# A change to a kernel

A Trainium2 kernel in Tile. Each change is traced through the code before it is run; then its result is given, and at the end why.

## The reference

~~~python
import numpy as np
import jax
import jax.numpy as jnp
def _softmax(x, axis=-1):
    return jax.nn.softmax(x, axis=axis)
def _gelu(x):
    return jax.nn.gelu(x, approximate=True)
def _silu(x):
    return jax.nn.silu(x)
def _sigmoid(x):
    return jax.nn.sigmoid(x)
def _layernorm(x, axis=-1, eps=1e-05):
    m = jnp.mean(x, axis=axis, keepdims=True)
    v = jnp.var(x, axis=axis, keepdims=True)
    return (x - m) / jnp.sqrt(v + eps)
def _scatter_add(tgt, idx, src, axis=0):
    return tgt.at[idx].add(src)
def _segment_sum(src, seg, n):
    return jax.ops.segment_sum(src, seg, n)
kernel_name = 'mk_prb_d1_jaxref_r2_e63069'
def setup_inputs(seed: int=0):
    np.random.seed(seed)
    _w = jnp.asarray
    def _L0_attn_setup():
        import jax, jax.numpy as jnp
        import numpy as np
        B, N, DM, H = (1, 1024, 512, 16)
        CURV = 1.0
        key = jax.random.key(seed)
        ks = jax.random.split(key, 5)
        s = 1.0 / np.sqrt(DM)
        x = jax.random.normal(ks[0], (B, N, DM), dtype=jnp.float32)
        Wq = jax.random.uniform(ks[1], (DM, DM), jnp.float32, -s, s)
        Wk = jax.random.uniform(ks[2], (DM, DM), jnp.float32, -s, s)
        Wv = jax.random.uniform(ks[3], (DM, DM), jnp.float32, -s, s)
        Wo = jax.random.uniform(ks[4], (DM, DM), jnp.float32, -s, s)
        return {'x': x, 'Wq': Wq, 'Wk': Wk, 'Wv': Wv, 'Wo': Wo}
    _L0_attn_in = _L0_attn_setup()
    def _L0_ffn_setup():
        import jax, jax.numpy as jnp
        import numpy as np
        INT4_QMAX = 7.0
        def simulate_quantize_int4(w):
            scale = jnp.max(jnp.abs(w)) / INT4_QMAX
            q = jnp.clip(jnp.round(w / scale), -8.0, 7.0)
            return q * scale
        key = jax.random.key(seed)
        k_x, k_w, k_bias, k_a, k_b = jax.random.split(key, 5)
        d_in, features, rank = (512, 512, 16)
        x = jax.random.normal(k_x, (4, 4096, d_in), dtype=jnp.float32)
        kernel = jax.random.normal(k_w, (d_in, features), dtype=jnp.float32)
        bias = jax.random.normal(k_bias, (features,), dtype=jnp.float32)
        a = jax.random.normal(k_a, (d_in, rank), dtype=jnp.float32) * (1.0 / np.sqrt(d_in))
        b = jax.random.normal(k_b, (rank, features), dtype=jnp.float32) * 0.01
        return {'x': x, 'kernel': kernel, 'bias': bias, 'a': a, 'b': b}
    _L0_ffn_in = _L0_ffn_setup()
    _d = {'L0_attn_x': _L0_attn_in['x'], 'L0_attn_Wq': _L0_attn_in['Wq'], 'L0_attn_Wk': _L0_attn_in['Wk'], 'L0_attn_Wv': _L0_attn_in['Wv'], 'L0_attn_Wo': _L0_attn_in['Wo'], 'L0_ffn_kernel': _L0_ffn_in['kernel'], 'L0_ffn_bias': _L0_ffn_in['bias'], 'L0_ffn_a': _L0_ffn_in['a'], 'L0_ffn_b': _L0_ffn_in['b']}
    _x0 = _d['L0_attn_x']
    _d['L0_attn_x'] = jax.random.normal(jax.random.fold_in(jax.random.key(seed), 1), (8, 1024, 512), dtype=_x0.dtype)
    del _x0
    return _d
def reference(L0_attn_x, L0_attn_Wq, L0_attn_Wk, L0_attn_Wv, L0_attn_Wo, L0_ffn_kernel, L0_ffn_bias, L0_ffn_a, L0_ffn_b):
    def _L0_attn_ref(x, Wq, Wk, Wv, Wo):
        import jax, jax.numpy as jnp
        import numpy as np
        B, N, DM, H = (1, 1024, 512, 16)
        CURV = 1.0
        b, n, d = x.shape
        hd = d // H
        def split_heads(t):
            return t.reshape(b, n, H, hd).transpose(0, 2, 1, 3)
        q = split_heads(x @ Wq.T)
        k = split_heads(x @ Wk.T)
        v = split_heads(x @ Wv.T)
        q_norm_sq = jnp.sum(q * q, axis=-1, keepdims=True)
        k_norm_sq = jnp.sum(k * k, axis=-1)[:, :, None, :]
        qk = jnp.einsum('bhnd,bhmd->bhnm', q, k)
        diff_sq = jnp.maximum(q_norm_sq + k_norm_sq - 2.0 * qk, 0.0)
        denom = jnp.maximum((1.0 - CURV * q_norm_sq) * (1.0 - CURV * k_norm_sq), 1e-06)
        cosh_arg = jnp.maximum(1.0 + 2.0 * CURV * diff_sq / denom, 1.0)
        distance = jnp.where(cosh_arg > 1.0, jnp.arccosh(jnp.maximum(cosh_arg, 1.0 + 1e-12)), 0.0)
        attn = jax.nn.softmax(-distance, axis=-1)
        out = jnp.einsum('bhnm,bhmd->bhnd', attn, v)
        out = out.transpose(0, 2, 1, 3).reshape(b, n, d)
        return out @ Wo.T
    def _L0_ffn_ref(x, kernel, bias, a, b):
        import jax, jax.numpy as jnp
        import numpy as np
        INT4_QMAX = 7.0
        def simulate_quantize_int4(w):
            scale = jnp.max(jnp.abs(w)) / INT4_QMAX
            q = jnp.clip(jnp.round(w / scale), -8.0, 7.0)
            return q * scale
        w = simulate_quantize_int4(kernel)
        y = jnp.einsum('bsd,df->bsf', x, w) + bias
        lora = jnp.einsum('bsr,rf->bsf', jnp.einsum('bsd,dr->bsr', x, a), b)
        return y + lora
    x = L0_attn_x
    xn = _layernorm(x, axis=-1)
    x = x + _L0_attn_ref(xn, L0_attn_Wq, L0_attn_Wk, L0_attn_Wv, L0_attn_Wo) + _L0_ffn_ref(xn, L0_ffn_kernel, L0_ffn_bias, L0_ffn_a, L0_ffn_b)
    return x
_drawn_inputs = setup_inputs
def setup_inputs(seed=0):
    import zlib
    import numpy as np
    out = dict(_drawn_inputs(seed))
    spreads = {}
    factors = {'L0_attn_Wq': 8.0,
     'L0_attn_Wk': 8.0,
     'L0_attn_Wv': 8.0,
     'L0_attn_Wo': 8.0,
     'L0_ffn_a': 8.0,
     'L0_ffn_b': 8.0}
    for name, (base, spread) in spreads.items():
        noise = np.random.default_rng([zlib.crc32(name.encode()), seed]).standard_normal(out[name].shape)
        drawn = base * np.exp(spread * noise) if base else spread * noise
        out[name] = jnp.asarray(drawn.astype(out[name].dtype))
    for name, factor in factors.items():
        out[name] = (out[name] * factor).astype(out[name].dtype)
    return out
~~~

## The kernel

This version passes the check below. Parts that the changes do not touch are left out, as marked.

~~~python
import math
from collections import deque
import concourse.bass as bass
import concourse.tile as tile
from concourse import mybir
from concourse._compat import with_exitstack
from concourse.masks import make_identity
F32 = mybir.dt.float32
I32 = mybir.dt.int32
F32R = mybir.dt.float32r
AF = mybir.ActivationFunctionType
ALU = mybir.AluOpType
AX = mybir.AxisListType
P = 128
HD = 32
N = 1024
HALF = 512
KT = 8
D = 512
DC = 4
LN_EPS = 1e-5
ROUND = 12582912.0
SQRT_SET = 3
LN_EXP_SET = 6
TINY = 1e-15
DENOM_MIN = 1e-6
V_SHIFT = 16
# ... lines 28 to 36 stand in the diff
def load_act_set(nc, which):
    nc.scalar.add_instruction(
        mybir.InstLoadActFuncSet(
            name=nc.get_next_instruction_name(),
            engine=mybir.EngineType.Activation,
            ins=[],
# ... lines 43 to 46 left out
class Fast:
    def __init__(self, ctx, tc, x, WqT, WkT, WvT, WoT, Wf, bias, laT, lb, out, least):
        self.tc, self.nc = tc, tc.nc
        self.x, self.out, self.least = x, out, least
        self.W = dict(q=WqT, k=WkT, v=WvT, o=WoT, f=Wf)
        self.bias, self.laT, self.lb = bias, laT, lb
        self.B = x.shape[0] // N
        self.const = ctx.enter_context(tc.tile_pool(name="const", bufs=1))
        self.pool = ctx.enter_context(tc.tile_pool(name="work", bufs=1))
        self.dram = ctx.enter_context(tc.tile_pool(name="dram", bufs=2, space=bass.MemoryType.DRAM))
        self.ps = ctx.enter_context(tc.tile_pool(name="ps", bufs=1, space=bass.MemoryType.PSUM))
        self.uid = 0
        self.events = {}
        self.now = -200
        self.prologue = True
        self.flip = 0
        self.stalls = 0
    def t(self, shape, tag, bufs=1, pool=None):
        self.uid += 1
        return (pool or self.pool).tile(shape, F32, tag=tag, name=f"{tag}_{self.uid}", bufs=bufs)
    def m(self, shape):
# ... lines 68 to 79 stand in the diff
        self.after(step - self.now, f, *args)
    def dma(self, steps, dst, src):
        self.after(steps, lambda: self.nc.sync.dma_start(dst, src))
    def setup(self):
        nc = self.nc
        self.ident = self.const.tile([P, P], F32, tag="ident", name="ident")
        make_identity(nc, self.ident)
        self.head_sum = self.const.tile([P, HD], F32, tag="head_sum", name="head_sum")
        nc.gpsimd.memset(self.head_sum, 0.0)
        for h in range(4):
            nc.gpsimd.memset(self.head_sum[h * HD : (h + 1) * HD, 8 * h : 8 * h + 1], 1.0)
        self.ones = self.const.tile([P, P], F32, tag="ones", name="ones")
        nc.gpsimd.memset(self.ones, 1.0)
# ... lines 93 to 106 left out
    def split_weight(self, which, scratch, layout):
# ... lines 108 to 110 left out
        src = self.W[which].rearrange("(c p) o -> p c o", p=P)
# ... lines 112 to 117 left out
        for i, part in enumerate((hi, w)):
            layout(scratch, i, part)
    def quantise(self, wf):
# ... lines 121 to 127 left out
        row = self.m([1, P])
# ... lines 129 to 148 left out
    def weights_qk(self):
        nc, dram = self.nc, self.dram
        self.wqk_d = dram.tile([DC, P, 2, 2, DC, P], F32, tag="wqk_d", name="wqk_d", bufs=1)
        for i, which in enumerate("qk"):
            def layout(d, j, part, i=i):
                for g in range(DC):
                    nc.sync.dma_start(d[g, :, i, j, :, :], part[:, :, g * P : (g + 1) * P])
            self.split_weight(which, self.wqk_d, layout)
    def weights_v(self):
        nc, dram = self.nc, self.dram
        self.wv_d = dram.tile([2, P, 2, DC, 2 * P], F32, tag="wv_d", name="wv_d", bufs=1)
        def layout(d, j, part):
            for h in range(2):
                nc.sync.dma_start(d[h, :, j, :, :], part[:, :, h * 2 * P : (h + 1) * 2 * P])
        self.split_weight("v", self.wv_d, layout)
    def weights_big(self):
        nc, dram = self.nc, self.dram
        self.big_d = {}
        for which in "fo":
            self.big_d[which] = dram.tile([P, 2, DC, D], F32, tag=f"w{which}_d", name=f"w{which}_d", bufs=1)
            def layout(d, j, part):
# ... lines 170 to 190 stand in the diff
    def passes(self, po, lhs, rhs, last=True):
        nc = self.nc
        n = 0
        for c in range(DC):
            for i, j in ((0, 0), (0, 1), (1, 0)):
                nc.tensor.matmul(po, r_(lhs(i, c)), r_(rhs(j, c)), start=(n == 0), stop=(last and n == 11))
# ... lines 197 to 203 stand in the diff
    @staticmethod
    def tokens(ap, b, t):
        r0 = b * N + t * P
# ... lines 207 to 220 stand in the diff
        self.nc.scalar.activation(rs, ve, AF.Sqrt)
# ... lines 222 to 228 stand in the diff
        nc.vector.tensor_scalar(nt, nt, -0.5, 1.5, ALU.mult, ALU.add)
# ... lines 230 to 236 stand in the diff
            self.after(3 + k, self.ln_stats, b, k)
# ... lines 238 to 246 stand in the diff
            self.xnT = self.t([P, 2, DC, N], "xnT")
        xnT = self.xnT
        xt = self.xin.pop((b, t))
        ptr = self.m([P, DC * P])
# ... lines 251 to 260 stand in the diff
        nc.scalar.copy(r_(hi), src)
        nc.vector.tensor_tensor(r_(lo), src, hi, ALU.subtract)
    def project_item(self, b, g, w, hf):
        nc = self.nc
        while self.chains < b * DC + g:
            yield None
# ... lines 267 to 283 stand in the diff
        nc = self.nc
        pn = self.m([P, HALF])
        for hf in range(2):
            for w in range(2):
                q = w * 2 + hf
                nc.tensor.matmul(
                    pn[q * HD : (q + 1) * HD, :],
                    self.head_sum,
                    self.sq[w][:, hf * HALF : (hf + 1) * HALF],
                    start=True,
# ... lines 294 to 300 stand in the diff
    def norm_rows(self, st):
        nq = self.dram.tile([2, 4, 2, HALF], F32, tag="nq", name=f"nq_{self.now}", bufs=2)
        for w in range(2):
            src = st["n2"][w * 64 : (w + 1) * 64 : 8, :]
            self.nc.sync.dma_start(nq[w].rearrange("h f j -> f h j"), src)
        st["box"] = self.t([64, 7, P], "w", W)
        nt = st["nt"] = st["box"][:, 0, :]
        self.nc.sync.dma_start(nt, nq.rearrange("w h f (s j) -> (w h f s) j", j=P))
        self.after(3, self.norms, st)
    def norms(self, st):
        nc = self.nc
        nt = st["nt"]
        nc.vector.tensor_tensor(self.norm_min, self.norm_min, nt, ALU.min)
# ... lines 314 to 328 left out
    def spread(self, st):
        nc = self.nc
        nb = self.dram.tile([2, 2, 4, N], F32, tag="nb", name=f"nb_{self.now}", bufs=2)
# ... lines 332 to 344 left out
    def scale(self, st, w):
        raw = st["raw"][w]
# ... lines 347 to 354 left out
    def scale_lo(self, st, w):
        raw, hi = st["raw"][w], st["bc"][w]
        self.nc.vector.tensor_tensor(r_(raw), raw, hi, ALU.subtract)
        self.dma(1, st["od"][w, 2 * w], raw)
        if w == 1:
            self.chains += 1
            b, g = st["bg"]
            pr = (b * DC + g) * 2
            self.after(2, self.waiting.extend, [(st, 0, pr), (st, 1, pr + 1)])
    def operands(self, st, i, pair):
        nc = self.nc
        ops = []
        for w, tag in ((0, "opq"), (1, "opk")):
            op = self.t([KR, 2, N], tag, 2)
            for hh in range(2):
                h = 2 * i + hh
                nc.sync.dma_start(op[0:96, hh, :], st["od"][w, :, h * HD : (h + 1) * HD, :])
            nc.sync.dma_start(op[96:KR, :, :], st["nd"][2 * w : 2 * w + 6, w, 2 * i : 2 * i + 2, :])
            ops.append(op)
        self.ops[pair] = ops
# ... lines 375 to 391 stand in the diff
        if t == KT - 2:
            self.after(1, self.value_sum, b, h, 1)
    def value_sum(self, b, h, t):
        v = self.v[b, h]
        if t == 1:
            self.vs[b, h] = self.t([P, 2, P], "vs", 1)
        vs = self.vs[b, h]
        for k in range(2):
            before = v[k][:, 0, :] if t == 1 else vs[:, k, :]
            self.nc.gpsimd.tensor_tensor(vs[:, k, :], before, v[k][:, t, :], ALU.add)
# ... lines 402 to 408 stand in the diff
            yield None
        vs = self.vs.pop((b, h)).rearrange("p k d -> p (k d)")
        pv = self.m([P, 4])
        for i in range(4):
            for hf in range(2):
                nc.tensor.matmul(
                    pv[hf * 64 : (hf + 1) * 64, i : i + 1],
                    vs[:, i * 64 : (i + 1) * 64],
                    self.ones[:, 0:1],
                    start=True,
# ... lines 419 to 426 stand in the diff
        nc = self.nc
        if t == 0:
# ... lines 429 to 435 stand in the diff
        toks = slice(t * P, (t + 1) * P)
        nc.tensor.matmul(po, r_(self.ones2), r_(self.bias2), start=True, stop=False)
        yield T_MM
        n = 0
        for c in range(DC):
            for i, j in ((0, 0), (0, 1), (1, 0)):
                nc.tensor.matmul(po, r_(xnT[:, i, c, toks]), r_(big[:, j, c, :]), start=False, stop=(n == 11))
                n += 1
# ... lines 444 to 457 stand in the diff
        nc.sync.dma_start(aT, src[:, :, :, t * P : (t + 1) * P])
        self.out_in[b, t] = aT
    def out_item(self, b, t):
        nc = self.nc
        if (b, t) not in self.out_in:
            self.out_load(b, t)
        if t + 1 < KT and t != 5:
            self.out_load(b, t + 1)
        aT, pk = self.out_in.pop((b, t)), self.pk[b, t // 2 * 2]
        row = pk[:, t % 2, :]
        big = self.big
        po = self.m([P, D])
        for _ in self.passes(po, lambda i, c: aT[:, i, c, :], lambda i, c: big[:, i, c, :]):
# ... lines 471 to 477 stand in the diff
    def scores(self, i):
# ... lines 479 to 485 stand in the diff
                psc[:, cols], r_(opk[:, hh, kt * P : (kt + 1) * P]), r_(opq[:, hh, cols]), start=True, stop=True
            )
# ... lines 488 to 566 stand in the diff
        nc = self.nc
        rd = self.dram.tile([4, HALF], F32, tag="rd", name=f"rd_{pair}", bufs=2)
        nc.sync.dma_start(rd.rearrange("q (p j) -> (q p) j", j=16), rec)
        rb = self.t([P, HALF], "ds", 2)
        nc.sync.dma_start(rb, rd.unsqueeze(1).to_broadcast([4, HD, HALF]))
        self.after(3, self.normalise, pair, rb)
    def evacuate(self, pair):
        b, g, pr = pair // 8, (pair % 8) // 2, pair % 2
# ... lines 575 to 581 stand in the diff
        self.nc.vector.tensor_tensor(o, o, rb, ALU.mult)
        self.after(1, self.normalise_hi, pair, o)
    def normalise_hi(self, pair, o):
        hi = self.t([P, HALF], "oh", 1)
        self.nc.scalar.copy(r_(hi), o)
        self.after(1, self.normalise_lo, pair, o, hi)
    def normalise_lo(self, pair, o, hi):
        b, g, pr = pair // 8, (pair % 8) // 2, pair % 2
        if pair % 8 == 0:
            self.attn[b] = self.dram.tile([2, D, N], F32, tag="attn", name=f"attn_{b}", bufs=2)
        self.nc.vector.tensor_tensor(r_(o), o, hi, ALU.subtract)
# ... lines 593 to 606 stand in the diff
        self.setup()
        self.ones2 = self.ones[0:2, :]
        self.weights_qk()
        self.weights_v()
        T = B * S
        items = deque()
        def add(b0, due, cost, f, *args):
# ... lines 614 to 671 stand in the diff
            drain(items.popleft()[3](0, k))
        for k in range(5):
            it = items.popleft()
            drain(it[3](*it[4]))
        for k in range(4):
            it = items.popleft()
            drain(it[3](*it[4]))
        while len(self.waiting) < 2:
            self.now += 1
            run_events()
        self.now += 1
        run_events()
        self.operands(*self.waiting.pop(0))
        assert 0 in self.ops, (self.now, self.events.keys())
        self.weights_big()
        self.load_big("f")
        self.now = -1
        before, self.events = self.events, {}
# ... lines 690 to 770 stand in the diff
        nc.sync.dma_start(row, mn)
        nc.vector.tensor_reduce(self.least, row, AX.X, ALU.min)
@with_exitstack
def fast_block(ctx, tc, *args):
    Fast(ctx, tc, *args).run()
@with_exitstack
def general_block(ctx, tc, x, WqT, WkT, WvT, WoT, Wf, bias, la, lb, out):
    nc = tc.nc
    B = x.shape[0] // N
    HG = P // HD
    R = la.shape[1]
    TH = HALF // P
    load_act_set(nc, LN_EXP_SET)
    const = ctx.enter_context(tc.tile_pool(name="g_const", bufs=1))
    pool = ctx.enter_context(tc.tile_pool(name="g_work", bufs=2))
    dram = ctx.enter_context(tc.tile_pool(name="g_dram", bufs=2, space=bass.MemoryType.DRAM))
    ps_s = ctx.enter_context(tc.tile_pool(name="g_ps_s", bufs=2, space=bass.MemoryType.PSUM))
    ps_av = ctx.enter_context(tc.tile_pool(name="g_ps_av", bufs=2, space=bass.MemoryType.PSUM))
    ps_m = ctx.enter_context(tc.tile_pool(name="g_ps_m", bufs=2, space=bass.MemoryType.PSUM))
# ... lines 790 to 810 left out
    def weight(src, name):
        w = const.tile([P, DC, src.shape[1]], F32, tag=name, name=name)
        nc.scalar.dma_start(w, src.rearrange("(c p) o -> p c o", p=P))
        return w
    wq = weight(WqT, "wq")
    wk = weight(WkT, "wk")
    wv = weight(WvT, "wv")
# ... lines 818 to 823 left out
    def quantise():
# ... lines 825 to 830 left out
        row = ps_m.tile([1, P], F32, tag="m", name="q_row")
# ... lines 832 to 844 left out
    xnT = {}
    def layer_norm(b, t):
        hf, j = divmod(t, TH)
        if j == 0:
            xnT[hf] = pool.tile([P, DC, HALF], F32, tag="xnT", name=f"xnT_{hf}", bufs=4)
        dst = xnT[hf]
        xt = pool.tile([P, D], F32, tag="x_in", name=f"x_{t}", bufs=3)
        nc.sync.dma_start(xt, rows(x, b, t))
        stats = pool.tile([P, nc.vector.BN_STATS_DIM], F32, tag="stats", name=f"st_{t}")
        mv = pool.tile([P, nc.vector.BN_AGGR_DIM], F32, tag="mv", name=f"mv_{t}")
        nc.vector.bn_stats(stats, xt)
        nc.vector.bn_aggr(mv, stats)
        rs = pool.tile([P, 1], F32, tag="rs", name=f"rs_{t}")
        ve = pool.tile([P, 1], F32, tag="ve", name=f"ve_{t}")
        nc.vector.tensor_scalar(ve, mv[:, 1:2], LN_EPS, None, ALU.add)
        nc.scalar.activation(rs, mv[:, 1:2], AF.Ln, bias=b_eps)
        nc.scalar.activation(rs, rs, AF.Exp, bias=b_zero, scale=-0.5)
        nt = pool.tile([P, 1], F32, tag="nt", name=f"nt_{t}")
# ... lines 863 to 874 left out
    def project(b, g, which, hf):
        s = groups.setdefault(g, Group())
        if which == "q" and hf == 0:
            s.pairs = {
                w: [
                    pool.tile([P, N], F32, tag=f"pair_{w}", name=f"{w}_{g}_{i}", bufs=3)
                    for i in range(HG // 2)
                ]
                for w in "qk"
            }
            s.sq = {}
        w = wq if which == "q" else wk
        pp = ps_m.tile([P, HALF], F32, tag="m", name=f"pp_{g}_{which}_{hf}")
        for c in range(DC):
            nc.tensor.matmul(
                pp, w[:, c, g * P : (g + 1) * P], xnT[hf][:, c, :], start=(c == 0), stop=(c == DC - 1)
            )
        sq = pool.tile([P, HALF], F32, tag="sq", name=f"sq_{g}_{which}_{hf}", bufs=3)
        nc.scalar.activation(sq, pp, AF.Square, bias=b_zero)
        s.sq[which, hf] = sq
        cols = slice(hf * HALF, (hf + 1) * HALF)
        for h in range(HG):
            r0 = (h % 2) * 64
            dst = s.pairs[which][h // 2][r0 : r0 + HD, cols]
            src = pp[h * HD : (h + 1) * HD, :]
            if which == "q":
                nc.vector.tensor_scalar(dst, src, -2.0, None, ALU.mult)
            else:
                nc.vector.tensor_copy(dst, src)
# ... lines 904 to 926 left out
        for i, rec in enumerate((qa, s.kb)):
# ... lines 928 to 933 left out
        pr = ps_m.tile([64, P], F32, tag="m", name=f"pr_{g}")
# ... lines 935 to 962 left out
        src = s.nd[h].rearrange("s n -> (s n)").partition_broadcast(P)
        nc.sync.dma_start(s.a[h].rearrange("p s n -> p (s n)"), src)
    attn = {}
    def scores(b, g, h, kt):
        s = groups[g]
        r0 = (h % 2) * 64
        rows = slice(r0, r0 + HD + 2)
        qp, kp = s.pairs["q"][h // 2], s.pairs["k"][h // 2]
        psc = ps_s.tile([P, N], F32, tag="psc", name=f"psc_{g}_{h}_{kt}")
        for hf in range(2):
            cols = slice(hf * HALF, (hf + 1) * HALF)
            nc.tensor.matmul(
                psc[:, cols], kp[rows, kt * P : (kt + 1) * P], qp[rows, cols], start=True, stop=True
            )
        a = s.a[h]
        bp, bm = (s.kb[:, h, i, kt : kt + 1] for i in range(2))
        u = pool.tile([P, N], F32, tag="u", name=f"u_{g}_{h}_{kt}", bufs=3)
        nc.vector.tensor_scalar(u, a[:, 1, :], bm, 1.0 / DENOM_MIN, ALU.mult, ALU.min)
        nc.vector.scalar_tensor_tensor(u, a[:, 0, :], bp, u, ALU.mult, ALU.min)
        nc.vector.scalar_tensor_tensor(u, psc, 0.0, u, ALU.max, ALU.mult)
        w = pool.tile([P, N], F32, tag="w", name=f"w_{g}_{h}_{kt}", bufs=5)
        nc.vector.scalar_tensor_tensor(w, u, 1.0, u, ALU.add, ALU.mult)
        nc.scalar.activation(w, w, AF.Ln, bias=b_lift, scale=2.0**-V_SHIFT)
        nc.scalar.activation(w, w, AF.Exp, bias=b_shift, scale=0.5)
        nc.gpsimd.tensor_tensor(w, w, u, ALU.add)
        return w
    def weights(w):
        nc.scalar.activation(w, w, AF.Ln, bias=b_one, scale=2.0)
        nc.scalar.activation(w, w, AF.Exp, bias=b_zero, scale=-1.0)
    pav_of = {}
    def average(b, g, h, kt, w):
        s = groups[g]
        if kt == 0:
            pav_of[g, h] = ps_av.tile([P, HALF], F32, tag="pav", name=f"pav_{g}_{h}")
        pav = pav_of[g, h]
        for hf in range(2):
            nc.tensor.matmul(
                pav[hf * 64 : hf * 64 + HD + 1, :],
                s.v[:, kt, h, :],
                w[:, hf * HALF : (hf + 1) * HALF],
                start=(kt == 0),
                stop=(kt == KT - 1),
            )
        if kt == KT - 1:
            normalise(b, g, h, pav_of.pop((g, h)))
# ... lines 1008 to 1011 left out
        for hf in range(2):
            nc.vector.tensor_copy(avT[:, hf * HALF : (hf + 1) * HALF], pav[hf * 64 : hf * 64 + HD + 1, :])
        av = ps_m.tile([P, KT, HD + 1], F32, tag="m", name=f"av_{g}_{h}")
        for t in range(KT):
            nc.tensor.transpose(av[:, t, :], avT[:, t * P : (t + 1) * P], ident[: HD + 1, : HD + 1])
        rec = pool.tile([P, KT, 1], F32, tag="rec", name=f"rec_{g}_{h}")
        nc.vector.reciprocal(rec, av[:, :, HD : HD + 1])
        c0 = g * P + h * HD
# ... lines 1020 to 1024 left out
        hf, j = divmod(t, TH)
        toks = slice(j * P, (j + 1) * P)
        xr = pool.tile([P, D], F32, tag="x_res", name=f"xr_{t}", bufs=3)
# ... lines 1028 to 1040 left out
        po = ps_m.tile([P, D], F32, tag="m", name=f"po_{t}")
# ... lines 1042 to 1079 left out
def kernel(**inputs):
# ... lines 1081 to 1084 left out
    B, N_, D_ = x.shape
# ... lines 1086 to 1100 left out
    args = [
        nc.dram_tensor(f"in_{n}", a.shape, mybir.dt.from_np(a.dtype), kind="ExternalInput").ap()
# ... lines 1103 to 1110 left out
~~~

## The check

Each version is built for the chip and then run in the instruction-level simulator with its race detector on. The run must end, and the outputs must be finite and agree with the reference within bounds. A version can fail by a data race, a semaphore race, a deadlock, NaN or inf, wrong values, a read of memory that it has not written, or a refusal by the build. The simulator fills memory that was never written with NaN and refuses most reads of bytes that still belong to an earlier tile. Tile gives a tile its slot at its first write; tiles of one tag take their slots in the order in which the code first writes them, while other ready work may be reordered; a deadlock over slots is found when the kernel is built.

## Change 1, to the kernel above

~~~diff
--- before.py
+++ after.py
@@ -28,9 +28,14 @@
 V_LIFT = 1e-19
 KR = 102
 NORM_LEAST = 16.0
-CAP = 2.4
-LAG = 8
-W = 11
+CAP = 2.0
+LAG = 5
+ON_POOL = (0, 2, 3, 5, 6)
+W = 13
+M_BUFS = 2
+CHAIN = 22
+V_AFTER = (0, 2)
+DONE = "products issued"
 T_MM = 0.216
 def r_(ap):
     return ap.bitcast(F32R)
@@ -68,12 +73,12 @@
         self.uid += 1
         tag = "m"
         if self.prologue:
-            self.flip = (self.flip + 1) % 4
+            self.flip = (self.flip + 1) % 2
             if self.flip:
-                return self.ps.tile([P, 2 * HALF], F32, tag="psc", name=f"mp_{self.uid}", bufs=3)[
+                return self.ps.tile([P, 2 * HALF], F32, tag="psc", name=f"mp_{self.uid}", bufs=2)[
                     : shape[0], : shape[1]
                 ]
-        return self.ps.tile(shape, F32, tag=tag, name=f"m_{self.uid}", bufs=1)
+        return self.ps.tile(shape, F32, tag=tag, name=f"m_{self.uid}", bufs=M_BUFS)
     def after(self, steps, f, *args):
         self.events.setdefault(max(self.now + steps, self.now + 1), []).append((f, args))
     def at(self, step, f, *args):
@@ -170,21 +175,26 @@
                 nc.sync.dma_start(d[:, j, :, :], part)
             self.split_weight(which, self.big_d[which], layout)
         self.bias2 = self.const.tile([2, D], F32, tag="bias2", name="bias2")
-        b0 = self.t([1, D], "row", 3)
-        b1 = self.t([1, D], "row", 3)
+        b0 = self.t([1, D], "row", 4)
+        b1 = self.t([1, D], "row", 4)
         nc.scalar.dma_start(b0, self.bias)
         nc.vector.tensor_copy(r_(b1), b0)
         nc.vector.tensor_tensor(r_(b0), b0, b1, ALU.subtract)
         nc.sync.dma_start(self.bias2[0:1, :], b1)
         nc.sync.dma_start(self.bias2[1:2, :], b0)
-    def load_w(self, kind, n):
-        w = self.t([P, 2 * 2 * DC * P], "wst")
+    def next_w(self):
+        if not self.w_parts:
+            return
+        kind, n, part = self.w_parts.popleft()
+        w = self.t([P, 2 * DC * P], "wst", 3)
         if kind == "qk":
-            self.wqk = w.rearrange("p (w i c o) -> p w i c o", w=2, i=2, c=DC)
-            self.nc.sync.dma_start(self.wqk, self.wqk_d[n])
+            src = self.wqk_d[n, :, part]
+            w = w.rearrange("p (i c o) -> p i c o", i=2, c=DC)
         else:
-            self.wv = w.rearrange("p (i c o) -> p i c o", i=2, c=DC)
-            self.nc.sync.dma_start(self.wv, self.wv_d[n])
+            src = self.wv_d[n, :, part]
+            w = w.rearrange("p (c o) -> p c o", c=DC)
+        self.nc.sync.dma_start(w, src)
+        self.w_loaded.append(w)
     def load_big(self, which):
         self.big = self.t([P, 2, DC, D], "big")
         self.nc.sync.dma_start(self.big, self.big_d[which])
@@ -197,7 +207,7 @@
                 n += 1
                 yield
     def ln_load(self, b, k):
-        xt = self.t([P, 2, D], "row", 3)
+        xt = self.t([P, 2, D], "row", 4)
         self.nc.sync.dma_start(xt, self.tokens(self.x, b, 2 * k))
         for j in range(2):
             self.xin[b, 2 * k + j] = xt[:, j, :]
@@ -207,14 +217,14 @@
         return ap[r0 : r0 + 2 * P, :].rearrange("(t p) d -> p t d", p=P)
     def ln_stats(self, b, k):
         nc = self.nc
-        mv = self.t([P, 2, 2], "mv", 2)
+        mv = self.t([P, 2, 2], "mv", 4)
         xts = [self.xin[b, t] for t in (2 * k, 2 * k + 1)]
         for j, xt in enumerate(xts):
-            stats = self.t([P, nc.vector.BN_STATS_DIM], "stats", 2)
+            stats = self.t([P, nc.vector.BN_STATS_DIM], "stats", 4)
             nc.vector.bn_stats(stats, xt)
             nc.vector.bn_aggr(mv[:, j, :], stats)
-        rs = self.t([P, 2], "rs", 2)
-        ve = self.t([P, 2], "ve", 2)
+        rs = self.t([P, 2], "rs", 4)
+        ve = self.t([P, 2], "ve", 4)
         nc.vector.tensor_scalar(ve, mv[:, :, 1], LN_EPS, None, ALU.add)
         self.after(1, self.ln_root, b, k, mv, rs, ve, xts)
     def ln_root(self, b, k, mv, rs, ve, xts):
@@ -222,7 +232,7 @@
         self.after(1, self.ln_apply, b, k, mv, rs, ve, xts)
     def ln_apply(self, b, k, mv, rs, ve, xts):
         nc = self.nc
-        nt = self.t([P, 2], "nt_", 2)
+        nt = self.t([P, 2], "nt_", 4)
         nc.vector.reciprocal(rs, rs)
         nc.vector.tensor_tensor(nt, rs, rs, ALU.mult)
         nc.vector.tensor_tensor(nt, nt, ve, ALU.mult)
@@ -230,7 +240,7 @@
         nc.vector.tensor_tensor(rs, rs, nt, ALU.mult)
         for j, xt in enumerate(xts):
             nc.vector.tensor_scalar(xt, xt, mv[:, j, 0:1], rs[:, j : j + 1], ALU.subtract, ALU.mult)
-        self.normed |= {(b, 2 * k), (b, 2 * k + 1)}
+        self.after(1, self.normed.update, [(b, 2 * k), (b, 2 * k + 1)])
     def ln_start(self, b):
         for k in range(2):
             self.ln_load(b, k)
@@ -238,9 +248,6 @@
         yield 0.0
     def ln_item(self, b, t):
         nc = self.nc
-        if t == 0 and b:
-            self.ln_load(b, 2)
-            self.after(2, self.ln_stats, b, 2)
         while (b, t) not in self.normed:
             yield None
         if t == 0:
@@ -251,10 +258,11 @@
         for c in range(DC):
             nc.tensor.transpose(ptr[:, c * P : (c + 1) * P], xt[:, c * P : (c + 1) * P], self.ident)
             yield 0.11
-        yield None
-        if t == 1:
-            self.ln_load(b, 3)
-            self.after(2, self.ln_stats, b, 3)
+        yield DONE
+        later = {1: 2, 3: 3}.get(t) if b else {1: 3}.get(t)
+        if later:
+            self.ln_load(b, later)
+            self.after(3, self.ln_stats, b, later)
         src = ptr.rearrange("p (c j) -> p c j", c=DC)
         hi = xnT[:, 0, :, t * P : (t + 1) * P]
         lo = xnT[:, 1, :, t * P : (t + 1) * P]
@@ -267,17 +275,16 @@
         if w == 0 and hf == 0:
             self.raw = [self.t([P, N], f"raw{i}") for i in range(2)]
             self.sq = [self.t([P, N], "w", W) for _ in range(2)]
+        if hf == 0:
+            self.wqk = self.w_loaded.popleft()
         raw, wqk, xnT = self.raw, self.wqk, self.xnT
         pp = self.m([P, HALF])
         cols = slice(hf * HALF, (hf + 1) * HALF)
-        for _ in self.passes(pp, lambda i, c: wqk[:, w, i, c, :], lambda i, c: xnT[:, i, c, cols]):
+        for _ in self.passes(pp, lambda i, c: wqk[:, i, c, :], lambda i, c: xnT[:, i, c, cols]):
             yield T_MM
-        if w == 1 and hf == 1:
-            if g in (0, 2):
-                self.load_w("v", g // 2)
-            elif g == 1 or b + 1 < self.B:
-                self.load_w("qk", (g + 1) % DC)
-        yield None
+        if hf == 1:
+            self.next_w()
+        yield DONE
         nc.scalar.activation(self.sq[w][:, cols], pp, AF.Square)
         nc.vector.tensor_scalar(raw[w][:, cols], pp, 1.0 if w else -2.0, None, ALU.mult)
     def square_sums_item(self, b, g):
@@ -294,7 +301,7 @@
                     stop=True,
                 )
                 yield 0.235
-        yield None
+        yield DONE
         n2 = self.t([P, HALF], "w", W)
         nc.scalar.copy(n2, pn)
         self.after(1, self.norm_rows, dict(raw=self.raw, n2=n2, bg=(b, g)))
@@ -375,17 +382,19 @@
     def value_item(self, b, h, t):
         nc = self.nc
         if t == 0:
-            self.v[b, h] = [self.t([P, KT, P], "v", 3) for _ in range(2)]
+            self.wv = [self.w_loaded.popleft() for _ in range(2)]
+            self.v[b, h] = [self.t([P, KT, P], "v", 4) for _ in range(2)]
         v, xnT, wv = self.v[b, h], self.xnT, self.wv
         pv = self.m([P, 2 * 2 * P])
         for j in range(2):
             toks = slice((t + j) * P, (t + j + 1) * P)
             po = pv[:, j * 2 * P : (j + 1) * 2 * P]
-            for _ in self.passes(po, lambda i, c: xnT[:, i, c, toks], lambda i, c: wv[:, i, c, :]):
+            for _ in self.passes(po, lambda i, c: xnT[:, i, c, toks], lambda i, c: wv[i][:, c, :]):
                 yield T_MM / 2
         if t == KT - 2:
-            self.load_w("qk", 1 + 2 * h)
-        yield None
+            self.next_w()
+            self.next_w()
+        yield DONE
         src = pv.rearrange("p (j k d) -> p j k d", j=2, k=2)
         for k in range(2):
             nc.scalar.copy(v[k][:, t : t + 2, :], src[:, :, k, :])
@@ -402,7 +411,7 @@
         if t + 1 < KT:
             self.after(1, self.value_sum, b, h, t + 1)
         else:
-            self.summed.add((b, h))
+            self.after(3, self.summed.add, (b, h))
     def value_sum_item(self, b, h):
         nc = self.nc
         while (b, h) not in self.summed:
@@ -419,8 +428,8 @@
                     stop=True,
                 )
                 yield 0.16
-        yield None
-        sv = self.t([P, 4], "sv", 2)
+        yield DONE
+        sv = self.t([P, 4], "sv", 4)
         nc.vector.tensor_copy(sv, pv)
         self.sv[b, h] = sv
     def ffn_item(self, b, t):
@@ -429,7 +438,7 @@
             self.park[b] = self.dram.tile([KT // 2, P, 2, D], F32, tag="park", name=f"park_{b}", bufs=2)
         xnT, big = self.xnT, self.big
         if t % 2 == 0:
-            self.xr = self.t([P, 2, D], "row", 3)
+            self.xr = self.t([P, 2, D], "row", 4)
             nc.sync.dma_start(self.xr, self.tokens(self.x, b, t))
         xr = self.xr[:, t % 2, :]
         po = self.m([P, D])
@@ -444,14 +453,14 @@
                 yield T_MM
         if t == KT - 1 and b:
             self.load_big("o")
-        yield None
+        yield DONE
         nc.vector.tensor_tensor(xr, po, xr, ALU.add)
         if t % 2:
             self.dma(1, self.park[b][t // 2], self.xr)
     def out_load(self, b, t):
         nc = self.nc
         if t % 2 == 0:
-            self.pk[b, t] = self.t([P, 2, D], "row", 3)
+            self.pk[b, t] = self.t([P, 2, D], "row", 4)
             nc.sync.dma_start(self.pk[b, t], self.park[b][t // 2])
         aT = self.t([P, 2, DC, P], "aT", 2)
         src = self.attn[b].rearrange("i (c p) n -> p i c n", p=P)
@@ -471,7 +480,7 @@
             yield T_MM
         if t == KT - 1 and b + 2 < self.B:
             self.load_big("f")
-        yield None
+        yield DONE
         nc.vector.tensor_tensor(row, po, row, ALU.add)
         if t % 2:
             self.dma(1, self.tokens(self.out, b, t - 1), self.pk.pop((b, t - 1)))
@@ -479,7 +488,7 @@
         nc = self.nc
         pair, kt, hh = i // 16, (i % 16) // 2, i % 2
         opq, opk = self.ops[pair]
-        psc = self.ps.tile([P, N], F32, tag="psc", name=f"psc_{i}", bufs=3)
+        psc = self.ps.tile([P, N], F32, tag="psc", name=f"psc_{i}", bufs=2)
         for hf in range(2):
             cols = slice(hf * HALF, (hf + 1) * HALF)
             nc.tensor.matmul(
@@ -488,79 +497,54 @@
         self.psc[i] = psc
     @staticmethod
     def on_pool(i):
-        return i % 8 in (1, 3, 5)
+        return i % 8 in ON_POOL
     def act1(self, i):
         self.w[i] = self.t([P, N], "w", W)
         self.nc.scalar.activation(self.w[i], self.psc[i], AF.Relu)
     def mid(self, i):
-        w = self.w[i]
-        psc = self.psc[i]
-        self.s[i] = w
-        if self.on_pool(i):
-            self.s[i] = self.t([P, N], "w", W)
-            self.psc.pop(i)
-        self.nc.vector.scalar_tensor_tensor(self.s[i], psc, 2.0, w, ALU.add, ALU.mult)
+        s = self.s[i] = self.t([P, N], "w", W)
+        self.nc.vector.scalar_tensor_tensor(s, self.psc.pop(i), 2.0, self.w[i], ALU.add, ALU.mult)
     def act2(self, i):
         self.nc.scalar.activation(self.s[i], self.s[i], AF.Sqrt)
     def weight(self, i):
         w, s = self.w[i], self.s.pop(i)
-        if self.on_pool(i):
-            self.nc.gpsimd.tensor_tensor(w, w, s, ALU.subtract)
-        else:
-            self.nc.vector.scalar_tensor_tensor(w, self.psc.pop(i), 0.0, s, ALU.max, ALU.subtract)
-    def presum(self, i):
-        pair, kt, hh = i // 16, (i % 16) // 2, i % 2
-        ws = self.t([P, N], "ws", 5)
-        self.nc.gpsimd.tensor_tensor(ws, self.w[i - 2], self.w[i], ALU.add)
-        self.ws[pair, kt // 2, hh] = ws
+        engine = self.nc.gpsimd if self.on_pool(i) else self.nc.vector
+        engine.tensor_tensor(w, w, s, ALU.subtract)
     def average(self, pair, kt):
-        nc = self.nc
         b, g, pr = pair // 8, (pair % 8) // 2, pair % 2
+        v = self.v[b, g // 2][g % 2]
+        c0 = pr * 64
+        self.sums("pav", pair, kt, [v[:, kt, c0 + hh * HD : c0 + (hh + 1) * HD] for hh in range(2)])
+    def totals(self, pair, kt):
+        self.sums("den", pair, kt, [self.ones[:, 0:HD]] * 2)
+        for hh in range(2):
+            del self.w[pair * 16 + kt * 2 + hh]
+    def sums(self, tag, pair, kt, lhs):
+        nc = self.nc
         if kt == 0:
-            self.pav[pair] = self.ps.tile([P, HALF], F32, tag="pav", name=f"pav_{pair}", bufs=1)
-        pav = self.pav[pair]
-        v = self.v[b, g // 2][g % 2]
+            self.acc[tag, pair] = self.ps.tile([P, HALF], F32, tag=tag, name=f"{tag}_{pair}", bufs=1)
+        acc = self.acc[tag, pair]
         for hf in range(2):
             for hh in range(2):
                 q = hf * 2 + hh
-                c0 = pr * 64 + hh * HD
+                w = self.w[pair * 16 + kt * 2 + hh]
                 nc.tensor.matmul(
-                    pav[q * HD : (q + 1) * HD, :],
-                    v[:, kt, c0 : c0 + HD],
-                    self.w[pair * 16 + kt * 2 + hh][:, hf * HALF : (hf + 1) * HALF],
+                    acc[q * HD : (q + 1) * HD, :],
+                    lhs[hh],
+                    w[:, hf * HALF : (hf + 1) * HALF],
                     start=(kt == 0),
                     stop=(kt == KT - 1),
                 )
-    def den_item(self, pair, part):
-        nc = self.nc
-        pd = self.m([P, HALF])
-        for k in range(2):
-            for hf in range(2):
-                for hh in range(2):
-                    q = hf * 2 + hh
-                    ws = self.ws[pair, part * 2 + k, hh]
-                    nc.tensor.matmul(
-                        pd[q * HD : (q + 1) * HD, :],
-                        self.ones[:, 0:HD],
-                        ws[:, hf * HALF : (hf + 1) * HALF],
-                        start=(k == 0),
-                        stop=(k == 1),
-                    )
-                    yield 0.235
-        yield None
+    def evacuate_totals(self, pair):
         ds = self.t([P, HALF], "ds", 2)
-        nc.scalar.copy(ds, pd)
-        if part == 0:
-            self.dc[pair] = self.t([P, 2, 16], "dc", 2)
-        dc = self.dc[pair]
-        self.dma(1, dc[:, part, :], ds[0:P:HD, :])
-        if part == 1:
-            self.after(3, self.inverse, pair)
-    def inverse(self, pair):
-        nc = self.nc
-        dc = self.dc.pop(pair)
-        rec = self.t([P, 16], "rec", 2)
-        nc.vector.scalar_tensor_tensor(rec, dc[:, 0, :], float(N), dc[:, 1, :], ALU.add, ALU.add)
+        self.nc.scalar.copy(ds, self.acc.pop(("den", pair)))
+        dc = self.t([P, 16], "dc", 4)
+        self.dma(1, dc, ds[0:P:HD, :])
+        self.after(3, self.inverse, pair, dc)
+    def inverse(self, pair, dc):
+        nc = self.nc
+        rec = self.t([P, 16], "rec", 4)
+        nc.vector.tensor_scalar(rec, dc, float(N), None, ALU.add)
         nc.vector.reciprocal(rec, rec)
         self.after(1, self.inverse_rows, pair, rec)
     def inverse_rows(self, pair, rec):
@@ -575,7 +559,7 @@
         o = self.t([P, HALF], "o", 1)
         sv = self.sv[b, g // 2]
         i = (g % 2) * 2 + pr
-        self.nc.scalar.activation(o, self.pav.pop(pair), AF.Identity, bias=sv[:, i : i + 1])
+        self.nc.scalar.activation(o, self.acc.pop(("pav", pair)), AF.Identity, bias=sv[:, i : i + 1])
         self.o[pair] = o
     def normalise(self, pair, rb):
         o = self.o.pop(pair)
@@ -593,14 +577,17 @@
         r0 = g * P + pr * 64
         for j, part in enumerate((hi, o)):
             self.dma(1, self.attn[b][j, r0 : r0 + 64, :].rearrange("p (f j) -> f p j", f=2), part)
+    def alone(self, f, args):
+        return f == self.square_sums_item or f == self.project_item and args[1:] == (0, 0, 0)
     def run(self):
         nc = self.nc
         self.ops, self.v, self.vs, self.sv, self.park, self.attn, self.out_in = {}, {}, {}, {}, {}, {}, {}
         self.s = {}
-        self.psc, self.w, self.ws, self.pav, self.dc, self.o = {}, {}, {}, {}, {}, {}
+        self.psc, self.w, self.acc, self.o = {}, {}, {}, {}
         B = self.B
         S = 128
         self.xin, self.normed, self.chains = {}, set(), 0
+        self.w_parts, self.w_loaded = deque(), deque()
         self.waiting, self.pk, self.summed = [], {}, set()
         for k in range(3):
             self.ln_load(0, k)
@@ -614,58 +601,68 @@
             items.append((b0, due, cost, f, args))
         for b in range(B):
             s = b * S
-            for t in range(KT):
-                add(-10000, s - 28, 0.44, self.ln_item, b, t)
-            def project(g):
-                nb, due = -10000, s + g * 32 - 18
-                for hf in range(2):
-                    for w in range(2):
-                        add(nb, due, 12 * T_MM, self.project_item, b, g, w, hf)
-                add(nb, due, 0.94, self.square_sums_item, b, g)
+            def project(b, g):
+                due = b * S + g * 32 - CHAIN
+                for w in range(2):
+                    for hf in range(2):
+                        add(-10000, due, 12 * T_MM, self.project_item, b, g, w, hf)
+                add(-10000, due, 0.94, self.square_sums_item, b, g)
+            def norm(b, t0, t1):
+                for t in range(t0, t1):
+                    add(-10000, b * S - CHAIN, 0.44, self.ln_item, b, t)
             def value(h):
                 for t in range(0, KT, 2):
-                    add(-10000, s + 64 * h - 3, 12 * T_MM, self.value_item, b, h, t)
+                    add(-10000, s + 64 * h + LAG - 2, 12 * T_MM, self.value_item, b, h, t)
             def value_sum(h):
-                add(-10000, s + 64 * h + 4, 1.28, self.value_sum_item, b, h)
-            def project_out(t0, t1):
-                for t in range(t0, t1):
-                    add(s + 16, s + S - 42, 12 * T_MM, self.out_item, b - 1, t)
+                add(-10000, s + 64 * h + 10, 1.28, self.value_sum_item, b, h)
+            def project_out(b, t0, t1):
+                if b >= 0:
+                    for t in range(t0, t1):
+                        add((b + 1) * S + 16, (b + 2) * S, 12 * T_MM, self.out_item, b, t)
             def ffn(t0, t1):
                 for t in range(t0, t1):
                     add(-10000, s + S - 60, 13 * T_MM, self.ffn_item, b, t)
             last = b + 1 == B
-            project(0)
-            if b > 1:
-                for t in (6, 7):
-                    add(-10000, s - 4, 12 * T_MM, self.out_item, b - 2, t)
+            if b == 0:
+                norm(0, 0, KT)
+                project(0, 0)
+            project_out(b - 2, 5, 6)
             value(0)
-            project(1)
+            project_out(b - 2, 6, 8)
+            project(b, 1)
             value_sum(0)
-            ffn(0, 4)
-            project(2)
-            ffn(4, 5)
+            ffn(0, 3)
+            project(b, 2)
+            ffn(3, 5)
             value(1)
             ffn(5, 8)
             value_sum(1)
-            if b == 0:
-                add(-10000, s + S - 42, 0.0, self.ln_start, b + 1)
-            if b:
-                project_out(0, 2)
-            project(3)
-            if b:
-                project_out(2, 8 if last else 5)
-            if b and not last:
-                add(-10000, s + S - 42, 0.0, self.ln_start, b + 1)
-                project_out(5, 6)
+            if not last:
+                add(-10000, s + S - 50, 0.0, self.ln_start, b + 1)
+            project(b, 3)
+            if last:
+                project_out(b - 1, 0, KT)
+            else:
+                for n in range(4):
+                    project_out(b - 1, n, n + 1)
+                    norm(b + 1, 2 * n, 2 * n + 2)
+                project_out(b - 1, 4, 5)
+                project(b + 1, 0)
         for k in range(3):
             self.ln_stats(0, k)
-        self.load_w("qk", 0)
+        for b in range(B):
+            for g in range(DC):
+                self.w_parts.extend(("qk", g, w) for w in range(2))
+                if g in V_AFTER:
+                    self.w_parts.extend(("v", V_AFTER.index(g), i) for i in range(2))
+        for _ in range(3):
+            self.next_w()
         def run_events():
             for f, args in self.events.pop(self.now, ()):
                 f(*args)
         def drain(gen):
             for c in gen:
-                if c is None:
+                if c in (None, DONE):
                     self.now += 1
                     run_events()
         for k in range(8):
@@ -690,81 +687,73 @@
         for k in sorted(before):
             self.events.setdefault(max(k, 0), []).extend(before[k])
         self.prologue = False
-        self.scores(0)
-        cur = None
-        credit = 0.0
-        urgent = None
-        paused = False
-        i = 0
-        self.now = -1
-        while i < T + LAG or items or self.events or cur is not None:
-            self.now += 1
-            go = i + 1 >= T or (i + 1) // 16 in self.ops
-            if go and i < T:
-                self.act1(i)
-                if i + 1 < T:
-                    self.scores(i + 1)
-                self.mid(i)
-            if paused:
-                c = next(cur, "end")
-                paused = c is None
-                if c == "end":
-                    cur = None
-                elif c is not None:
-                    credit -= c
-            if go and 0 <= i - 1 < T:
-                self.act2(i - 1)
-                self.weight(i - 1)
-            j = {5: 2, 7: 3, 0: 6, 1: 7}.get(i % 8)
-            if go and j is not None:
-                j = i - {2: 3, 3: 4, 6: 2, 7: 2}[j]
-                if 0 <= j < T:
-                    self.presum(j)
-                    if j % 8 == 7:
-                        items.appendleft((i, i + 200, 0.0, self.den_item, (j // 16, j % 16 // 8)))
-                        urgent = i + 4
-            av = go and i % 2 == 0 and 0 <= i - LAG < T
-            if av:
-                j = (i - LAG) // 2
-                pair, kt = j // KT, j % KT
-                self.average(pair, kt)
-                if kt == KT - 1:
-                    self.after(1, self.evacuate, pair)
-            if self.waiting and self.waiting[0][2] * 16 - 15 <= i:
-                self.operands(*self.waiting.pop(0))
-            run_events()
-            if not go:
-                self.stalls += 1
-            rate, cum = 0.0, 0.0
-            for b0, due, cost, f, args in items:
-                cum += cost
-                if due <= i + 160:
-                    rate = max(rate, cum / max(due - i, 1))
-                else:
-                    break
-            credit = min(credit + rate + 0.235, 6.0) if i < T else 1e9
-            spent = 0.47 if av else 0.0
-            while not paused and (credit > 0 and (spent < CAP or i >= T) or urgent is not None and i >= urgent):
-                if cur is None:
-                    if not items or items[0][0] > i - 0:
+        engines = {getattr(mybir.EngineType, e) for e in ("PE", "Activation", "DVE", "Pool")}
+        with self.tc.manual_schedule(engines=engines):
+            self.scores(0)
+            cur = None
+            credit = 0.0
+            pending = []
+            i = 0
+            self.now = -1
+            while i < T + LAG or items or self.events or cur is not None or pending:
+                self.now += 1
+                go = i + 1 >= T or (i + 1) // 16 in self.ops
+                if go and i < T:
+                    self.act1(i)
+                    if i + 1 < T:
+                        self.scores(i + 1)
+                    self.mid(i)
+                for it in pending:
+                    assert next(it, None) is None
+                pending = []
+                if go and 0 <= i - 1 < T:
+                    self.act2(i - 1)
+                    self.weight(i - 1)
+                av = go and 0 <= i - LAG < T
+                if av:
+                    j = (i - LAG) // 2
+                    pair, kt = j // KT, j % KT
+                    odd = (i - LAG) % 2
+                    (self.totals if odd else self.average)(pair, kt)
+                    if kt == KT - 1:
+                        self.after(1, self.evacuate_totals if odd else self.evacuate, pair)
+                if self.waiting and self.waiting[0][2] * 16 - 15 <= i:
+                    self.operands(*self.waiting.pop(0))
+                run_events()
+                if not go:
+                    self.stalls += 1
+                rate, cum = 0.0, 0.0
+                for b0, due, cost, f, args in items:
+                    cum += cost
+                    if due <= i + 160:
+                        rate = max(rate, cum / max(due - i, 1))
+                    else:
                         break
-                    it = items.popleft()
-                    cur = it[3](*it[4])
-                    if it[3] == self.den_item:
-                        urgent = None
-                c = next(cur, "end")
-                if c == "end":
-                    cur = None
-                elif c is None:
-                    paused = True
-                    break
-                else:
-                    credit -= c
-                    spent += c
-            i += go
-            if go and i == T:
-                for t in range(KT):
-                    items.append((i + 16, i + 20, 12 * T_MM, self.out_item, (B - 1, t)))
+                credit = min(credit + rate, 6.0) if i < T else 1e9
+                spent = 0.94 if av else 0.0
+                while credit > 0 and (spent < CAP or i >= T):
+                    if cur is None:
+                        if not items or items[0][0] > i or len(pending) == M_BUFS:
+                            break
+                        if pending and self.alone(*items[0][3:]):
+                            break
+                        it = items.popleft()
+                        cur = it[3](*it[4])
+                    c = next(cur, "end")
+                    if c is None:
+                        break
+                    if c == "end":
+                        cur = None
+                    elif c == DONE:
+                        pending.append(cur)
+                        cur = None
+                    else:
+                        credit -= c
+                        spent += c
+                i += go
+                if go and i == T:
+                    for t in range(KT):
+                        items.append((i + 16, i + 20, 12 * T_MM, self.out_item, (B - 1, t)))
         mn = self.t([64, 1], "mn")
         nc.vector.tensor_reduce(mn, self.norm_min, AX.X, ALU.min)
         row = self.t([1, 64], "mnr")
~~~

### Trace

1. The diff, in order.
 - Constants: `CAP` 2.0, `LAG` 5, `W` 13, `M_BUFS` 2, `CHAIN`, `V_AFTER`, `DONE`.
 - `m()`: prologue alternates over tag `psc` (now 2 bufs) and `m` (now 2).
 - `load_w` becomes `next_w`: tag `wst`, three 1024-column slots, queues `w_parts` and `w_loaded`.
 - `row` 3 to 4, small LN tags 2 to 4, `v` 3 to 4; `normed` is updated one step later.
 - `ln_item`, `project_item`, `square_sums_item`, `value_item`, `out_item`, `ffn_item`, `value_sum_item`: `yield None` before evacuation becomes `yield DONE`.
 - `mid`/`weight`: `s` always gets its own tile; subtraction is on Pool or Vector.
 - `presum`, `den_item` and tag `ws` go; `totals` accumulates in a new PSUM tag `den`.
 - Item order is rewritten; the main loop runs under `manual_schedule` with a `pending` list.

2. PSUM space. `psc` holds [128,1024] fp32, two banks, times 2 = 4. `m` is one bank times 2, `pav` 1, `den` 1. The total is 8 of 8 banks, so it fits exactly, and no two live tags share a bank.

3. SBUF growth. `W` adds 2×4096, `row` 4096, `v` 4096, and `wst` goes from 8192 to 3×4096 = 12288, adding 4096. That is 20480 bytes. Removed `ws` gave 5×4096 = 20480. The rest (`mv`, `stats`, `rs`, `sv`, `rec`) grows by a few hundred bytes; `dc` stays 256. The total cannot be formed from the printed lines.

4. Are the weight parts consumed in the order queued? The queue for a batch is q0,k0,v0a,v0b,q1,k1,q2,k2,v1a,v1b,q3,k3. Items run project 0, value 0, project 1, project 2, value 1, project 3. `self.wqk = self.w_loaded.popleft()` fires at `hf == 0`, and the loop is now `w` outside and `hf` inside, so one part serves both halves. Three loads come first: q0,k0,v0a. After q's second half `next_w` brings v0b, after k's it brings q1; value 0 pops v0a,v0b and at `t == KT - 2` loads k1,q2. At most three are resident, and each fourth load follows the code's last matmul on the oldest. `wqk_d[n, :, part]` is [128,2,4,128] and `wv_d[n, :, part]` is [128,4,256]; both match the rearranged 1024 columns.

5. Could PE read something whose evacuation is not yet written in code? Evacuations now run at the next step, from `pending`. Square sums read `sq`, and the first projection of a batch reads `xnT`; `alone` holds exactly those until `pending` is empty. Out items are separated from these data. `value_sum_item` waits on `summed`. The old `xnT` is last read by `project(b, 3)`, ahead of `norm(b + 1, ...)` in the items. Closed.

6. `m` slots: with one pending and one current, both are used; a second pending stops new starts through `len(pending) == M_BUFS`. The next step drains pending before any new item, so a third tile always follows an earlier evacuation in code.

7. Fixed engine order and `psc`: `scores(i + 1)` is issued after `act1(i)` and needs the slot of i-1, whose last reader `mid(i - 1)` was coded one step earlier. No cycle.

8. Does tag `w` exceed 13 in program order? At i=6: w0..w6 are live (totals of j=0 run later in the step), plus s5 and s6: 9. A projection chain adds two `sq`, then `n2`, then `box`, and the next chain cannot start before `chains` rises. Nine plus two is 11. Lines of `spread` that may add tiles are left out, and two spare slots remain in that count.

9. Accumulators. For pair 0, `average` kt=7 runs at i=19 and `evacuate` at 20; pair 1's first average is at i=21. `totals` kt=7 runs at 20, `evacuate_totals` at 21, next `totals` at 22. Both single-buffer tags are read out in code before reuse. Four quadrants each get `start` at kt=0; the Trainium skill's PSUM page says the written bits are cleared per bank and quadrant, so quadrants do not disturb each other. Each q uses output partitions 32q..32q+31, a legal column position.

10. Values. `w` is Relu of the scores, so `w - s` equals the former `max(psc, 0) - s`. The denominator was a sum of pair sums in two parts plus N; now all eight kt accumulate and `tensor_scalar(rec, dc, float(N), ...)` adds N once. `dc` is [128,16], 2048 elements, against `ds[0:P:HD, :]` at 4×512. The Pool subtraction has SBUF operands only.

11. Is `sv` present at `evacuate`? For batch start s the value item is due s+3, so its pending copy is near s+4. Sums t=1..7 take s+5..s+11, `summed` lands at s+14, the item issues near s+15, and `sv` is set near s+16. `evacuate` reads it at s+20. Ahead of it, out 5..7, value 0 and project 1 cost about 29.5 over the 32 steps s-22..s+10; a step with averages admits five matmuls from 0.94 to above 2.0, about 1.08. A batch needs about 115 of roughly 138. For h=1 the need is s+84 against about s+80. In batch 0 the sums are finished before the main loop starts, early enough.

12. `big`: `ffn_item` t=7 loads "o" for b≥1; out 0..4 use it in batch b, out 5..7 at the head of the next list, and out 7 reloads "f" before the next `ffn`. `project_out(-1, ...)` is skipped. Batch 7 runs out 0..7 of batch 6 and keeps "o" for its own outputs.

13. `row` order in a batch: x0,x1,pk0, then x2 and pk2 in either order, x3,pk4,pk6. The fifth, pk2 or x2, is loaded after x0's transposes; x3 after x1's; pk4 after x2's. Four slots suffice. `aT` for t=5 is preloaded by t=4 and waits with one slot to spare. `v` needs v[b,0] and v[b,1], four tiles, and v[b,0] is finished by s+70.

14. The tail. Last `totals` at i=1028, evacuation 1029, copy 1030, `inverse` 1032, rows 1033, `normalise` 1036, high 1037, low 1038, `attn` writes 1039. The appended outputs have b0 = 1040, one step later in code. `attn` is therefore written before `out_load` reads it.

15. Forecast. No step reaches a failure. The riskiest access is PE reading `xnT` or `sq` in fixed order, closed by `if pending and self.alone(*items[0][3:])`. Remaining doubt is the hidden SBUF total, the tiles in `spread`, and the thin margin for `sv`. A pass is expected.

Verdict before the run: it passes the check (chance of passing: 80 in 100).

### Result

The version gave wrong values.

~~~text
output 0 (8, 1024, 512): relative error 8.668e-01 (under 2e-2 is asked for); farthest at (5, 233, 64): 1.5074224472045898 for -113.82072448730469
~~~

## Trying a fix

Token 233 is in tile t=1 of batch 5; -113.82 is wanted, 1.507 came out. `ffn_item` t=1 reaches `yield DONE` and goes to `pending`. Credit and `spent` are unchanged, so the same `while` starts t=2, which sets `self.xr` to a new row tile. Only in the next step does t=1 resume and execute `self.dma(1, self.park[b][t // 2], self.xr)`: it parks tokens 256 to 511, before their sums are added. Tiles 3 and 5 suffer likewise; 7 has no successor in its batch. Thus 6 of 8 tiles lose the dominant FFN term; sqrt(0.75) = 0.866 fits 8.668e-01 as a norm ratio. The replacement of `yield None` by DONE set it off. The generator must keep its own tile; other printed resumptions use locals, keyed entries or attributes guarded by `chains`.

~~~diff
--- before.py
+++ after.py
@@ -441,5 +441,6 @@
             self.xr = self.t([P, 2, D], "row", 4)
             nc.sync.dma_start(self.xr, self.tokens(self.x, b, t))
-        xr = self.xr[:, t % 2, :]
+        xr_pair = self.xr
+        xr = xr_pair[:, t % 2, :]
         po = self.m([P, D])
         toks = slice(t * P, (t + 1) * P)
@@ -457,5 +458,5 @@
         nc.vector.tensor_tensor(xr, po, xr, ALU.add)
         if t % 2:
-            self.dma(1, self.park[b][t // 2], self.xr)
+            self.dma(1, self.park[b][t // 2], xr_pair)
     def out_load(self, b, t):
         nc = self.nc
~~~

Each generator now holds the pair that it adds into, so park receives both finished halves even after the next item replaces `self.xr`. No tile or space is added. The DMA is coded two steps after DONE, long before the fourth following `row` allocation reuses that slot. The error's size is explained by the missing FFN alone, which leaves little room for a second large fault; a small attention error could still hide beneath it. A pass is likely. Chance of passing: 92 in 100.

The patched version passed the check.

The pass confirms the cause; the patched version was not run on a chip. The patch cures the fault: each odd `ffn_item` stores the tile that its own sum went into. It adds no wait or tile and gives up no overlap. `self.sq`, also read after `DONE`, needs no mend while `chains` holds back the next rebinding. The run does not test the norm reading of the error.

## Why change 1 failed

The rule is in the code: a Python attribute read after a `yield` has whatever value it holds on resumption, so a generator that can be overtaken by an item that rebinds the attribute has to bind the object before it yields.

In the kernel before the change, `while not paused` let no other item start before the suspended one had finished. A chip would be harmed too: the emitted DMA names the wrong source, whatever the timing (not run).

The trace in hindsight. Step 5 stopped short. It asked only whether "PE read something whose evacuation is not yet written in code" and closed on `alone`, assuming that a delayed evacuation still means the same objects. Which names the code after `yield DONE` evaluates was not listed. Step 13 followed the `row` tiles of `out_load` and `ln_load`, so its order in a batch leaves out four of the twelve: no step visited those of `ffn_item`. Step 15 therefore placed the riskiest access with PE and forecast a pass, while the wrong tile was the source of a DMA.

The printed lines decide it: `ffn(0, 3)`, `ffn(3, 5)` and `ffn(5, 8)` each put an even t directly behind an odd one. One item costs 13 × 0.216 = 2.808, more than the 2.0 of `CAP` plus one matmul, so no item before it can end in the same step as it and fill `pending`; the even item is admitted each time.

To carry over. When a change lets a new work item start while an earlier generator is suspended, list every `self.` name read after the yield and check which later item rebinds it before the resumption.
